# A change to a kernel

A Trainium2 kernel in Tile for eight cores. Each change is traced through the code before it is run; then its result is given, and at the end why.

## The inputs

From the reference program:

~~~python
kernel_name = 'mk_seq_preln_d2_jaxref_r8_9781be'
~~~

The reference program's inputs, by name, type and shape, before any split over the cores:

~~~text
L0_attn_x: bfloat16 [8, 256, 128]
L0_attn_Wqa: bfloat16 [128, 64]
L0_attn_Wqb: bfloat16 [64, 128]
L0_attn_Wkva: bfloat16 [128, 32]
L0_attn_Wkvb: bfloat16 [32, 64]
L0_attn_Wout: bfloat16 [128, 128]
L0_attn_bout: bfloat16 [128]
L0_ffn_W1: bfloat16 [8, 128, 512]
L0_ffn_b1: bfloat16 [8, 512]
L0_ffn_W2: bfloat16 [8, 512, 128]
L0_ffn_b2: bfloat16 [8, 128]
L0_ffn_gate_W: bfloat16 [128, 8]
L0_ffn_shared_W: bfloat16 [128, 128]
L0_ffn_shared_b: bfloat16 [128]
L0_ffn_gamma: bfloat16 [128]
L0_ffn_beta: bfloat16 [128]
L1_attn_norm_w: bfloat16 [128]
L1_attn_Wq: bfloat16 [128, 128]
L1_attn_Wk: bfloat16 [128, 128]
L1_attn_Wv: bfloat16 [128, 128]
L1_attn_Wo: bfloat16 [128, 128]
L1_attn_Wu: bfloat16 [128, 128]
L1_ffn_gate_w: bfloat16 [128, 8]
L1_ffn_gate_b: bfloat16 [8]
L1_ffn_w1: bfloat16 [8, 128, 512]
L1_ffn_b1: bfloat16 [8, 512]
L1_ffn_w2: bfloat16 [8, 512, 128]
L1_ffn_b2: bfloat16 [8, 128]
~~~

## The kernel

This version passes the check below. Parts that the changes do not touch are left out, as marked.

~~~python
import numpy as np
import ml_dtypes
from contextlib import ExitStack
import concourse.bass as bass
import concourse.tile as tile
from concourse import mybir
F32 = mybir.dt.float32
BF = mybir.dt.bfloat16
ALU = mybir.AluOpType
AF = mybir.ActivationFunctionType
AX = mybir.AxisListType
P = 128
def input_shard_spec():
    return {"L0_attn_x": (("core_a", "core_b", "hbm"), None, None)}
def _const_bf():
    i = np.arange(P)
    maskq = np.where(i[None, :] > i[:, None], -30000.0, 0.0)
    same = (i[:, None] // 32) == (i[None, :] // 32)
    cum = (same & (i[:, None] <= i[None, :])).astype(float)
    seg = ((i[:, None] // 32) == np.arange(4)[None, :]) / 32.0
    blk = ((i[:, None] // 8) == np.arange(16)[None, :]).astype(float)
    blk = np.repeat(blk[:, :, None], 9, axis=2).reshape(P, 144)
# ... lines 23 to 31 left out
    for k, v in parts.items():
        offs[k] = (o, o + v.shape[1])
        o += v.shape[1]
    arr = np.concatenate([v for v in parts.values()], axis=1).astype(ml_dtypes.bfloat16)
    return np.ascontiguousarray(arr), offs
# ... lines 37 to 50 left out
def kernel(tc, ins, outs):
    nc = tc.nc
    V, S, G, T, SY = nc.vector, nc.scalar, nc.gpsimd, nc.tensor, nc.sync
    ET = mybir.EngineType
# ... lines 55 to 62 left out
    with tc.tile_pool(name="sb", bufs=1) as sb, tc.tile_pool(name="wk", bufs=2) as wk, es:
        made = {}
        def st(shape, dt, name):
            if name not in made:
                made[name] = sb.tile(shape, dt, name=name)
            return made[name]
        ph_ = {"stack": None, "n": 0}
        def close_phase():
            if ph_["stack"] is not None:
                ph_["stack"].close()
                ph_["stack"] = None
        def phase(**tags):
            close_phase()
            ph_["n"] += 1
            ph_["stack"] = ExitStack()
            ph_["ps"] = ph_["stack"].enter_context(
                tc.tile_pool(name=f"ps{ph_['n']}", bufs=1, space=bass.MemoryType.PSUM, reuse_waits="tile"))
            ph_["tags"] = tags
        def bank(name, tag="b", dt=F32):
            return ph_["ps"].tile([P, 512 if dt == F32 else 1024], dt, name=name, tag=tag, bufs=ph_["tags"][tag])
# ... lines 83 to 92 left out
        SY.dma_start(out=wbs[64:96, 0:64], in_=ins["L0_attn_Wkvb"][:, :])
        cf = st([P, cf_np.shape[1]], F32, "cf")
        SY.dma_start(out=cf[:], in_=cf_d[:, :])
        boutb = st([P, P], BF, "boutb")
# ... lines 97 to 108 left out
        SY.dma_start(out=rows[:, 128:136], in_=ins["L1_ffn_gate_b"][:].unsqueeze(0))
        W1, W2, B2 = [], [], []
        for l in range(2):
            W1.append(st([P, 8, 512], BF, f"w1_{l}"))
            W2.append(st([P, 8, 4, P], BF, f"w2_{l}"))
            B2.append(st([8, P], BF, f"b2_{l}"))
        cb = st([P, cb_np.shape[1]], BF, "cb")
        lw = st([P, 5, P], BF, "lw")
        nw = st([P, 1], BF, "nw")
        gb = st([P, 2, P], BF, "gb")
        def load_ffn(l, n1, n2, nb2):
            SY.dma_start(out=B2[l][:], in_=ins[nb2][:, :])
            for h in range(2):
                e = slice(4 * h, 4 * h + 4)
                SY.dma_start(out=W1[l][:, e, :], in_=ins[n1][e].rearrange("e d f -> d e f"))
                SY.dma_start(out=W2[l][:, e], in_=ins[n2][e].rearrange("e (c p) o -> p e c o", p=P))
        load_ffn(0, "L0_ffn_W1", "L0_ffn_W2", "L0_ffn_b2")
        SY.dma_start(out=cb[:], in_=cb_d[:, :])
        SY.dma_start(out=gb[:, 0, :], in_=ins["L0_ffn_gamma"][:].partition_broadcast(P))
        SY.dma_start(out=gb[:, 1, :], in_=ins["L0_ffn_beta"][:].partition_broadcast(P))
        for i, k in enumerate(["Wq", "Wk", "Wv", "Wo", "Wu"]):
            SY.dma_start(out=lw[:, i, :], in_=ins["L1_attn_" + k][:, :])
        SY.dma_start(out=nw[:], in_=ins["L1_attn_norm_w"][:].unsqueeze(1))
        f1_gate = st([P, 8], BF, "f1_gate")
        SY.dma_start(out=f1_gate[:], in_=ins["L1_ffn_gate_w"][:, :])
        sel = st([8, 8 * P], BF, "sel")
        SY.dma_start(out=sel[:], in_=sel_d[:, :])
        load_ffn(1, "L1_ffn_w1", "L1_ffn_w2", "L1_ffn_b2")
        def c_(k):
            a, b = co[k]
            return cb[:, a:b]
        onesb = st([P, P], BF, "onesb")
        G.memset(onesb[:], 1.0)
        ones = onesb[0:1, :]
        identt = st([P, P], BF, "identt")
        G.affine_select(out=identt[:], in_=onesb[:], pattern=[[-1, P]], compare_op=ALU.is_equal, fill=0.0,
                        base=0, channel_multiplier=1)
        ident = identt[:]
        keep = st([P, P], BF, "keep")
        negj = st([P, P], BF, "negj")
        V.memset(negj[:], -1.0 / P)
        epst = st([P, 2], F32, "epst")
        V.memset(epst[:, 0:1], 1e-5)
        V.memset(epst[:, 1:2], 1e-11 / (1.0 + 1e-6))
        eps5, eps11 = epst[:, 0:1], epst[:, 1:2]
        S.preload_act_table_set("natural_log_exp_and_others")
        def stats_a(x, i, name):
            mv = st([P, 2, 2], F32, name + "mv")
            b6 = wk.tile([P, 6], F32, name=f"{name}b6{i}", tag="b6", bufs=4)
            V.bn_stats(out=b6[:], in_=x[:, i, :])
            V.bn_aggr(out=mv[:, i, :], in_=b6[:])
            return mv
        def stats_pair(x, name):
            mv = st([P, 2, 2], F32, name + "mv")
            b6 = [wk.tile([P, 6], F32, name=f"{name}b6{i}", tag="b6", bufs=4) for i in range(2)]
            for i in range(2):
                V.bn_stats(out=b6[i][:], in_=x[:, i, :])
            for i in range(2):
                V.bn_aggr(out=mv[:, i, :], in_=b6[i][:])
            return mv
        def rsqrt(mv, i, name, bias=None):
            rs = st([P, 2], F32, name + "rs")
            ln_ = st([P, 2], F32, name + "ln")
            S.activation(out=ln_[:, i], in_=mv[:, i, 1], func=AF.Ln, bias=eps5 if bias is None else bias)
            S.activation(out=rs[:, i], in_=ln_[:, i], func=AF.Exp, scale=-0.5)
            return rs
        ONE = [slice(0, 1), slice(1, 2)]
        def warm(n, tag="b", d=None):
            if d is None:
                ph_["w"] = ph_.get("w", 0) + 1
                d = bank(f"warm{ph_['w']}", tag)
            for _ in range(n):
                T.matmul(d[:], lhsT=ident, rhs=W1[0][:, 0, :], start=True, stop=True, skip_group_check=True)
            return d
        def transposes(name, srcs, tag="b"):
            pt = bank(name, tag, BF)
            for k, s_ in enumerate(srcs):
                T.transpose(out=pt[:, k * P:(k + 1) * P], in_=s_, identity=ident)
            return pt
        qb = st([P, 2, 16, 32], BF, "qb")
        kb = st([P, 2, 4, 32], BF, "kb")
        wc = st([96, 352], BF, "wc")
        vau = st([P, 2, 4, 9], BF, "vau")
        V.memset(wc[:], 0.0)
        V.memset(qb[:], 0.0)
        G.memset(kb[:], 0.0)
        G.memset(kb[:, :, :, 24:25], 1.0)
        G.memset(vau[:], 1.0)
        G.affine_select(out=keep[:], in_=onesb[:], pattern=[[1, P]], compare_op=ALU.is_ge, fill=0.0,
                        base=0, channel_multiplier=-1)
        keep64 = st([P, 64], BF, "keep64")
        for h in range(2):
            G.tensor_copy(out=keep64[64 * h:64 * h + 64, :], in_=keep[64 * h:64 * h + 64, 64 * h:64 * h + 64])
        pxt = transposes("pxt", [x0[:, 0, :], x0[:, 1, :]])
        xT = st([P, 256], BF, "xT")
        mv0 = [stats_a(x0, i, "a") for i in range(2)][0]
        S.copy(out=xT[:], in_=pxt[:, 0:256])
        pw = bank("pw")
        T.matmul(pw[:, 0:96], lhsT=ident, rhs=wa[:], start=True, stop=False)
        T.matmul(pw[:, 0:96], lhsT=negj[:], rhs=wa[:], start=False, stop=True)
        wah = st([P, 96], BF, "wah")
        wal = st([P, 96], BF, "wal")
        q4 = wbs[0:64, :].rearrange("p (g j d) -> p j g d", g=4, j=4)
        qd = wc[0:64, 0:128].rearrange("p (j g d) -> p j g d", j=4, g=4)
        qsd = wc[0:64, 160:288].rearrange("p (j g d) -> p j g d", j=4, g=4)
        k4 = wbs[64:96, 0:64].rearrange("p (g d two) -> p g d two", g=4, two=2)
        ksd = wc[64:96, 288:320].rearrange("p (g d) -> p g d", g=4)
        G.tensor_copy(out=qd, in_=q4)
        G.tensor_copy(out=wc[64:96, 128:160].rearrange("p (g d) -> p g d", g=4), in_=k4[:, :, :, 0])
        G.tensor_copy(out=wc[64:96, 320:352].rearrange("p (g d) -> p g d", g=4), in_=k4[:, :, :, 1])
        V.tensor_copy(out=wah[:], in_=pw[:, 0:96])
        V.tensor_copy(out=qsd[:, :, :, 0::2], in_=q4[:, :, :, 1::2])
        V.tensor_tensor(out=wal[:], in0=pw[:, 0:96], in1=wah[:], op=ALU.subtract)
        V.tensor_copy(out=qsd[:, :, :, 1::2], in_=q4[:, :, :, 0::2])
        V.tensor_copy(out=ksd[:, :, 0::2], in_=k4[:, :, 1::2, 0])
        V.tensor_copy(out=ksd[:, :, 1::2], in_=k4[:, :, 0::2, 0])
        pqa = bank("pqa")
        T.matmul(pqa[0:96, 0:256], lhsT=wah[:], rhs=xT[:], start=True, stop=False)
        T.matmul(pqa[0:96, 0:256], lhsT=wal[:], rhs=xT[:], start=False, stop=True)
        rs0 = rsqrt(mv0, slice(0, 2), "a")
        qah = st([96, 256], BF, "qah")
        qal = st([96, 256], BF, "qal")
        V.tensor_copy(out=qah[:], in_=pqa[0:96, 0:256])
        V.tensor_tensor(out=qal[:], in0=pqa[0:96, 0:256], in1=qah[:], op=ALU.subtract)
        cst = st([P, 2, 16], F32, "cst")
        rot = st([P, 2, 2, 160], F32, "rot")
        rr = st([P, 2, 160], F32, "rr")
        pqs = []
# ... lines 237 to 243 left out
        def rope_mul(i):
            V.tensor_tensor(
                out=rot[:, i].rearrange("p c (h d) -> p c h d", d=8),
                in0=pqs[i][:, 0:320].rearrange("p (c h d) -> p c h d", c=2, d=8),
                in1=cst[:, i, :].rearrange("p (c d) -> p c d", c=2).unsqueeze(2).to_broadcast([P, 2, 20, 8]),
                op=ALU.mult)
        def rope_add(i):
            V.tensor_tensor(out=rr[:, i], in0=rot[:, i, 0, :], in1=rot[:, i, 1, :], op=ALU.add)
            rq = rr[:, i, 0:128].rearrange("p (h d) -> p h d", d=8)
            rk = rr[:, i, 128:160].rearrange("p (h d) -> p h d", d=8)
            S.copy(out=kb[:, i, :, 0:16].rearrange("p h (c d) -> p h c d", c=2),
                   in_=rk.unsqueeze(2).to_broadcast([P, 4, 2, 8]))
            S.copy(out=qb[:, i, :, 0:24].rearrange("p h (c d) -> p h c d", c=3)[:, :, 0::2, :],
                   in_=rq.unsqueeze(2).to_broadcast([P, 16, 2, 8]))
            S.activation(out=vau[:, i, :, 0:8], in_=pqs[i][:, 320:352].rearrange("p (g d) -> p g d", g=4),
                         func=AF.Copy, scale=rs0[:, i:i + 1])
            return rq, rk
        def low_terms(i, rq, rk):
            V.tensor_tensor(out=kb[:, i, :, 16:24], in0=rk, in1=kb[:, i, :, 0:8], op=ALU.subtract)
            V.tensor_tensor(out=qb[:, i, :, 8:16], in0=rq, in1=qb[:, i, :, 0:8], op=ALU.subtract)
# ... lines 264 to 271 left out
        def q_transpose(name, with_k):
            pts = [bank(f"{name}{jj}", "b", BF) for jj in range(2)]
            pkt = bank(name + "k", "b", BF) if with_k else None
            for i in range(2):
                if with_k:
                    T.transpose(out=pkt[:, i * P:(i + 1) * P], in_=kb[:, i].rearrange("p g c -> p (g c)"), identity=ident)
                for j in range(4):
                    T.transpose(out=pts[j // 2][:, (j % 2) * 256 + i * P:(j % 2) * 256 + (i + 1) * P],
                                in_=qb[:, i, 4 * j:4 * j + 4, :].rearrange("p g c -> p (g c)"), identity=ident)
            if with_k:
                V.tensor_copy(out=kT[:], in_=pkt[:, 0:256])
            for jj in range(2):
                (S.copy if jj else V.tensor_copy)(
                    out=qT[:, 2 * jj:2 * jj + 2], in_=pts[jj][:, 0:512].rearrange("p (j t) -> p j t", j=2))
        q_transpose("qTp", True)
# ... lines 287 to 291 left out
        def attn0(check):
# ... lines 293 to 297 left out
            def scores(u):
# ... lines 299 to 301 left out
                if p < 2:
                    T.matmul(s2[:], lhsT=kT[r, 0:P], rhs=qT[r, 2 * p:2 * p + 2, :].rearrange("p j t -> p (j t)"),
                             start=True, stop=True)
                else:
                    T.matmul(s2[:], lhsT=kT[r, P:256], rhs=qT[r, :, P:256], start=True, stop=True)
                pT = pTs[u] = wk.tile([P, 512], BF, name=f"pT{p}{g}", tag="pT", bufs=12)
                S.activation(out=pT[:], in_=s2[:], func=AF.Exp, scale=float(8 ** -0.5))
                if p < 2:
                    v_ = pT[:].rearrange("p (j i t) -> p j i t", j=2, i=2)[:, :, 0, :]
                else:
                    v_ = pT[:].rearrange("p (j t) -> p j t", j=4)
                masks[u] = (v_, 2 if p < 2 else 4)
            def mask(u):
                v_, n = masks[u]
                kp = keep[:].unsqueeze(1).to_broadcast([P, n, P])
                if check:
                    V.tensor_tensor(out=v_, in0=v_, in1=kp, op=ALU.mult)
                else:
                    V.scalar_tensor_tensor(out=v_, in0=v_, scalar=1e30, in1=kp, op0=ALU.min, op1=ALU.mult)
            def values(u):
                p, g = u
                pT = pTs[u]
                first = u == (0, 0)
                for jj in range(2 if p < 2 else 4):
                    h = 4 * g + jj + (2 * p if p < 2 else 0)
                    if p < 2:
                        b = 2 * jj * P
                        T.matmul(o_ps[0][:, h, :], lhsT=pT[:, b:b + P], rhs=vau[:, 0, g, :],
                                 start=first and jj == 0, stop=True, skip_group_check=True)
                        T.matmul(o_ps[1][:, h, :], lhsT=pT[:, b + P:b + 256], rhs=vau[:, 0, g, :],
                                 start=first and jj == 0, stop=False, skip_group_check=True)
                    else:
                        T.matmul(o_ps[1][:, h, :], lhsT=pT[:, jj * P:(jj + 1) * P], rhs=vau[:, 1, g, :],
                                 start=False, stop=True, skip_group_check=True)
            rsum = st([P, 2, 16], F32, "rsum")
            ob = st([P, 2, P], BF, "ob")
# ... lines 338 to 340 left out
            def finish(i):
                V.tensor_tensor(out=ob[:, i, :].rearrange("p (h d) -> p h d", d=8), in0=o_ps[i][:, :, 0:8],
                                in1=rsum[:, i, :].unsqueeze(2).to_broadcast([P, 16, 8]), op=ALU.mult)
            def turn(i):
                pt = transposes(f"pot{i}", [ob[:, i, :]], "s")
                (V.tensor_copy if i else S.copy)(out=oT[:, i, :], in_=pt[:, 0:P])
            def project(i):
                px[i] = bank(f"px{i}", "s")
                T.matmul(px[i][:, 0:P], lhsT=oT[:, i, :], rhs=wout[:], start=True, stop=True)
            def residual(i):
                V.tensor_tensor(out=x1[:, i, :], in0=px[i][:, 0:P], in1=xp[:, i, :], op=ALU.add)
            U = units
# ... lines 353 to 375 left out
        def sums_ok():
            rsum = made["rsum"]
            ok = st([P, 2, 32], F32, "ok")
            rs_ = rsum[:].rearrange("p i h -> p (i h)")
            V.tensor_scalar(out=ok[:, 0], in0=rs_, scalar1=1e-30, scalar2=None, op0=ALU.is_gt)
            V.scalar_tensor_tensor(out=ok[:, 1], in0=rs_, scalar=1e30, in1=ok[:, 0], op0=ALU.is_lt, op1=ALU.mult)
            okb = st([P, 1], BF, "okb")
            V.tensor_reduce(out=okb[:], in_=ok[:, 1], axis=AX.X, op=ALU.min)
            return okb
        def count_ok(okb):
            pf = bank("pfl", "m")
            T.matmul(pf[0:1, 0:1], lhsT=okb[:], rhs=onesb[:, 0:1], start=True, stop=True)
            return pf
        def row_max():
# ... lines 390 to 392 left out
            for kind, (qi, ki) in enumerate([(0, 0), (1, 1), (1, 0)]):
                for g in range(4):
# ... lines 395 to 397 left out
                    if kind < 2:
                        T.matmul(o, lhsT=ident, rhs=maskb, start=True, stop=False, skip_group_check=True)
                    for j in range(4):
                        T.matmul(o[:, j, :], lhsT=qT[r, j, qi * P:(qi + 1) * P], rhs=kT[r, ki * P:(ki + 1) * P],
                                 start=(kind == 2), stop=True, skip_group_check=True)
                    V.tensor_reduce(out=mx[:, kind, g, :], in_=o, axis=AX.X, op=ALU.max)
            qb4 = qb[:].rearrange("p i (j g) c -> p i g j c", g=4)
# ... lines 405 to 409 left out
        def ffn_front(l, x, gate_w, mv, residual, fill, after_gate):
# ... lines 411 to 415 left out
            rs = st([P, 2], F32, f"f{l}rs")
            def evict(dst, pt, i):
                if l == 0:
                    V.tensor_copy(out=dst[:, i * P:(i + 1) * P], in_=pt[:, 0:P])
                else:
                    V.tensor_copy(out=dst[:].rearrange("p (q m) -> p q m", q=2)[:, :, 64 * i:64 * i + 64],
                                  in_=pt[:, 0:P].rearrange("p (m q) -> p q m", q=2))
            def norm(i):
                V.tensor_scalar(out=hh[:, i, :], in0=x[:, i, :], scalar1=mv[:, i, 0:1], scalar2=rs[:, i:i + 1],
                                op0=ALU.subtract, op1=ALU.mult)
            def norm_low(E, i):
                E.tensor_scalar(out=hf[:, i, :], in0=x[:, i, :], scalar1=mv[:, i, 0:1], scalar2=rs[:, i:i + 1],
                                op0=ALU.subtract, op1=ALU.mult)
                E.tensor_tensor(out=hl[:, i, :], in0=hf[:, i, :], in1=hh[:, i, :], op=ALU.subtract)
            rsqrt(mv, ONE[0], f"f{l}")
            if l == 0:
                residual(1)
            phase(y=2, h=5, m=1)
            stats_a(x, 1, f"f{l}")
            if l == 0:
                warm(4, "h")
                norm(0)
                pt = transposes(f"ph{l}0", [hh[:, 0, :]], "y")
                norm_low(G, 0)
            rsqrt(mv, ONE[1], f"f{l}")
            if l == 0:
                S.preload_act_table_set("gelu_and_others")
            if l == 1:
                warm(5, "h")
                norm(0)
                pt = transposes(f"ph{l}0", [hh[:, 0, :]], "y")
                norm_low(G, 0)
            norm(1)
            evict(hT, pt, 0)
            fill()
            evict(hT, transposes(f"ph{l}1", [hh[:, 1, :]], "y"), 1)
            pt = transposes(f"pl{l}0", [hl[:, 0, :]], "y")
            norm_low(V, 1)
            evict(hlT, pt, 0)
            early = [ffn_w1(l, hT, 0)]
            evict(hlT, transposes(f"pl{l}1", [hl[:, 1, :]], "y"), 1)
            top = st([P, 2, 8], F32, f"top{l}")
            lgs = st([P, 2, 8], F32, f"lgs{l}")
            def gate():
                pg = bank(f"pg{l}", "m")
                lg = pg[:, 0:16].rearrange("p (i e) -> p i e", i=2)
                for i in range(2):
                    c = slice(i * P, (i + 1) * P)
                    T.matmul(lg[:, i], lhsT=hT[:, c], rhs=gate_w[:], start=True, stop=False)
                    if l == 1:
                        T.matmul(lg[:, i], lhsT=ones, rhs=rows[:, 128:136], start=False, stop=False)
                    T.matmul(lg[:, i], lhsT=hlT[:, c], rhs=gate_w[:], start=False, stop=True)
                V.tensor_copy(out=lgs[:], in_=lg)
                for i in range(2):
                    V.max(out=top[:, i, :], in_=lgs[:, i])
            def after():
                after_gate(lgs, top)
            early.append(ffn_w1(l, hT, 1, after, gate))
            return hT, lgs, top, early
        def ffn_w1(l, hT, e, mid=None, between=None):
            hs = [wk.tile([P, 2, 256], BF, name=f"hE{l}{e}{a}", tag="hE", bufs=8) for a in range(2)]
            pHs = [None, None]
            def mm(a):
                pHs[a] = bank(f"pH{l}{e}{a}", "h")
                for k in range(2):
                    c = 2 * a + k
                    T.matmul(pHs[a][:, k * 256:(k + 1) * 256], lhsT=W1[l][:, e, c * P:(c + 1) * P], rhs=hT[:], start=True, stop=True)
            def act(a):
                for k in range(2):
                    b = b1T[:, l, 4 * e + 2 * a + k:4 * e + 2 * a + k + 1]
                    o = pHs[a][:, k * 256:(k + 1) * 256]
                    if l == 0 or a == 0 or e % 2 == 0:
                        S.activation(out=hs[a][:, k, :], in_=o, func=AF.Gelu if l == 0 else AF.Relu, bias=b)
                    else:
                        V.tensor_scalar(out=hs[a][:, k, :], in0=o, scalar1=b, scalar2=0.0, op0=ALU.add, op1=ALU.max)
            mm(0)
            if between is not None:
                between()
            mm(1)
            act(0)
            if mid is not None:
                mid()
            act(1)
            return hs
        def ffn_w2(l, e, hs, comb, acc, dst):
            py = [bank(f"py{l}{e}{i}", "y" if e < 5 else "h") for i in range(2)]
            runs = [(0, 3), (1, 3), (0, 4), (1, 4)] if e == 7 else [(0, 4), (1, 4)]
            done = [0, 0]
            for i, n in runs:
                for c in range(done[i], n):
                    T.matmul(py[i][:, 0:P], lhsT=hs[c // 2][:, c % 2, i * P:(i + 1) * P], rhs=W2[l][:, e, c, :],
                             start=(c == 0), stop=(c == 3))
                done[i] = n
            for i in range(2):
                V.scalar_tensor_tensor(out=dst[:, i, :], in0=py[i][:, 0:P], scalar=comb[:, i, e:e + 1],
                                       in1=acc[:, i, :], op0=ALU.mult, op1=ALU.add)
        def ffn_experts(l, hT, early, comb, first, acc, dst, hooks):
            hs = list(early)
            for e in range(8):
                for h in hooks.get(("v", e), ()):
                    h()
                ffn_w2(l, e, hs[e], comb, first if e == 0 else acc, dst if e == 7 else acc)
                for h in hooks.get(("p", e), ()):
                    h()
                if len(hs) < 8:
                    hs.append(ffn_w1(l, hT, len(hs)))
        def b2_hooks(l, comb, acc):
            cbf = st([P, 2, 8], BF, f"cbf{l}")
            cT = st([8, 256], BF, f"cT{l}")
            t = {}
            def a():
                V.tensor_copy(out=cbf[:], in_=comb[:])
            def b():
                t["p"] = bank(f"pct{l}", "m", BF)
                for i in range(2):
                    T.transpose(out=t["p"][0:8, i * P:(i + 1) * P], in_=cbf[:, i, :], identity=ident)
            def c():
                V.tensor_copy(out=cT[:], in_=t["p"][0:8, 0:256])
            def d():
                t["b"] = bank(f"pb{l}", "m")
                for i in range(2):
                    T.matmul(t["b"][:, i * P:(i + 1) * P], lhsT=cT[:, i * P:(i + 1) * P], rhs=B2[l][:], start=True, stop=True)
            def f():
                V.tensor_tensor(out=acc[:], in0=acc[:], in1=t["b"][:, 0:256].rearrange("p (i d) -> p i d", i=2), op=ALU.add)
            return {("v", 0): [a], ("p", 1): [b], ("v", 2): [c], ("p", 2): [d], ("v", 3): [f]}
        def ffn0(mv, residual, first):
            def fill():
                if first:
                    pb1 = bank("pb1", "h", BF)
                    for l in range(2):
                        T.transpose(out=pb1[:, l * 32:(l + 1) * 32], in_=b1s[:, l, :], identity=ident[0:32, 0:32])
                    V.tensor_copy(out=b1T[:].rearrange("p l c -> p (l c)"), in_=pb1[:, 0:64])
            dl = st([P, 2], F32, "dl")
            th = st([P, 2], F32, "th")
            w2m = st([P, 2], F32, "w2m")
            comb = st([P, 2, 8], F32, "comb0")
            m1 = st([P, 2, 8], F32, "m1")
            m2 = st([P, 2, 8], F32, "m2")
            def after_gate(lg, top):
                V.tensor_tensor(out=dl[:], in0=top[:, :, 0], in1=top[:, :, 1], op=ALU.subtract)
                S.activation(out=th[:], in_=dl[:], func=AF.Tanh, scale=0.5)
                for i in range(2):
                    V.tensor_scalar(out=m2[:, i], in0=lg[:, i], scalar1=top[:, i, 1:2], scalar2=None, op0=ALU.is_ge)
                V.tensor_scalar(out=w2m[:], in0=th[:], scalar1=-0.5, scalar2=0.5, op0=ALU.mult, op1=ALU.add)
                for i in range(2):
                    V.tensor_scalar(out=m1[:, i], in0=lg[:, i], scalar1=top[:, i, 0:1], scalar2=th[:, i:i + 1],
                                    op0=ALU.is_ge, op1=ALU.mult)
                for i in range(2):
                    V.scalar_tensor_tensor(out=comb[:, i], in0=m1[:, i], scalar=w2m[:, i:i + 1], in1=m2[:, i],
                                           op0=ALU.add, op1=ALU.mult)
            hT, lg, top, early = ffn_front(0, x1, f0_gate, mv, residual, fill, after_gate)
            psh = bank("psh", "m")
            for i in range(2):
                T.matmul(psh[:, i * P:(i + 1) * P], lhsT=hT[:, i * P:(i + 1) * P], rhs=f0_sw[:], start=True, stop=False)
                T.matmul(psh[:, i * P:(i + 1) * P], lhsT=ones, rhs=rows[:, 0:128], start=False, stop=True)
            sh = st([P, 2, P], F32, "sh")
            shh = st([P, 2, P], F32, "shh")
            S.activation(out=sh[:].rearrange("p i d -> p (i d)"), in_=psh[:, 0:256], func=AF.Gelu)
            V.tensor_scalar(out=shh[:], in0=sh[:], scalar1=0.5, scalar2=None, op0=ALU.mult)
            early.append(ffn_w1(0, hT, 2))
            acc = st([P, 2, P], F32, "acc0")
            x1b = st([P, 2, P], F32, "x1b")
            for i in range(2):
                G.tensor_tensor(out=x1b[:, i], in0=x1[:, i], in1=gb[:, 1, :], op=ALU.add)
            hooks = b2_hooks(0, comb, acc)
            if first:
                t = {}
                def sums():
                    t["ok"] = sums_ok()
                def count():
                    t["pf"] = count_ok(t["ok"])
                def store():
                    V.tensor_copy(out=flag[:], in_=t["pf"][0:1, 0:1])
                def lw_t():
                    t["lw"] = transposes("plw", [lw[:, k, :] for k in range(5)], "m")
                def lw_out():
                    V.tensor_copy(out=lwT[:].rearrange("p k d -> p (k d)"), in_=t["lw"][:, 0:640])
                    V.tensor_scalar(out=nwf[:], in0=nw[:], scalar1=(1.0 + 1e-6) ** -0.5, scalar2=None, op0=ALU.mult)
                for k, f in [(("v", 2), sums), (("p", 3), count), (("v", 4), store), (("p", 4), lw_t), (("v", 5), lw_out)]:
                    hooks.setdefault(k, []).append(f)
            ffn_experts(0, hT, early, comb, shh, acc, acc, hooks)
            warm(8, "h")
            S.preload_act_table_set("natural_log_exp_and_others")
            x2 = st([P, 2, P], F32, "x2")
            mv = stats_pair(acc, "o")
            for i in range(2):
                rs = rsqrt(mv, ONE[i], "o")
            def scaled(i):
                V.scalar_tensor_tensor(out=x2[:, i], in0=acc[:, i], scalar=mv[:, i, 0:1], in1=gb[:, 0, :],
                                       op0=ALU.subtract, op1=ALU.mult)
            def added(i):
                V.scalar_tensor_tensor(out=x2[:, i], in0=x2[:, i], scalar=rs[:, i:i + 1], in1=x1b[:, i],
                                       op0=ALU.mult, op1=ALU.add)
            return x2, scaled, added
        lwT = st([P, 5, P], BF, "lwT")
        nwf = st([P, 1], F32, "nwf")
        def attn1(x2, scaled, added):
            phase(a=4, b=3, l=1)
            z = st([P, 2, P], F32, "z")
            zb = st([P, 2, P], BF, "zb")
            xn = st([P, 2, P], BF, "xn")
            zT = st([P, 2, P], BF, "zT")
            xnT = st([P, 2, P], BF, "xnT")
            va2 = st([P, 2, 16, 9], BF, "va2")
            G.memset(va2[:], 1.0)
            scaled(0)
            scaled(1)
            added(0)
            added(1)
            mv = stats_pair(x2, "c")
            for i in range(2):
                rx = rsqrt(mv, ONE[i], "cx", eps11)
            rz = rsqrt(mv, slice(0, 2), "c")
            pts = []
            for i in range(2):
                V.tensor_scalar(out=xn[:, i], in0=x2[:, i], scalar1=mv[:, i, 0:1], scalar2=rx[:, i:i + 1],
                                op0=ALU.subtract, op1=ALU.mult)
                pts.append(transposes(f"pxn{i}", [xn[:, i]], "b"))
                if i == 0:
                    wt = warm(1, "a")
            for i in range(2):
                V.tensor_scalar(out=xnT[:, i], in0=pts[i][:, 0:P], scalar1=nwf[:, 0:1], scalar2=None, op0=ALU.mult)
            for i in range(2):
                V.tensor_scalar(out=zb[:, i], in0=x2[:, i], scalar1=mv[:, i, 0:1], scalar2=rz[:, i:i + 1],
                                op0=ALU.subtract, op1=ALU.mult)
                G.tensor_scalar(out=z[:, i], in0=x2[:, i], scalar1=mv[:, i, 0:1], scalar2=rz[:, i:i + 1],
                                op0=ALU.subtract, op1=ALU.mult)
            pqk = st([P, 2, 256], BF, "pqk")
            pps, exs, rls = [], [], []
            for i in range(2):
                pp = bank(f"pp{i}", "a")
                pps.append(pp)
                T.matmul(pp[:, 0:384], lhsT=xnT[:, i], rhs=lwT[:, 0:3].rearrange("p k d -> p (k d)"), start=True, stop=True)
                exs.append(wk.tile([P, 256], F32, name=f"ex{i}", tag="ex"))
                rls.append(wk.tile([P, 256], F32, name=f"rl{i}", tag="rl"))
                S.activation(out=exs[i][:], in_=pp[:, 0:256], func=AF.Exp)
                S.activation(out=rls[i][:], in_=pp[:, 0:256], func=AF.Relu)
            for i in range(2):
                S.copy(out=va2[:, i, :, 0:8], in_=pps[i][:, 256:384].rearrange("p (h d) -> p h d", d=8))
            pzt = transposes("pzt", [zb[:, 0], zb[:, 1]], "b")
            pm = bank("pm", "l")
            for i in range(2):
                T.matmul(pm[:, 4 * i:4 * i + 4], lhsT=zb[:, i], rhs=c_("seg"), start=True, stop=True)
                T.matmul(pm[:, 128 + i * P:128 + (i + 1) * P], lhsT=c_("cum"), rhs=zb[:, i], start=True, stop=True)
            S.copy(out=zT[:].rearrange("p i t -> p (i t)"), in_=pzt[:, 0:256])
            mst = st([P, 8], BF, "mst")
            def feature(i):
                V.scalar_tensor_tensor(out=pqk[:, i], in0=exs[i][:], scalar=1.0, in1=rls[i][:], op0=ALU.min, op1=ALU.add)
            qTf = st([P, 2, P], BF, "qTf")
            kTf = st([P, 2, P], BF, "kTf")
            qm = st([P, 2, 4, P], BF, "qm")
            hmv = c_("hm").rearrange("p (j t) -> p j t", j=4)
            vflat = [va2[:, i].rearrange("p h d -> p (h d)") for i in range(2)]
            sbr = st([P, 7, 144], BF, "sbr")
            sbk = st([P, 7, 144], BF, "sbk")
            def states(q):
                pst = bank(f"pst{q}", "b")
                nn = 3 if q < 2 else 1
                for n in range(3 * q, 3 * q + nn):
                    o = pst[:, (n % 3) * 144:(n % 3) * 144 + 144]
                    if n < 4:
                        m = 32 * (n + 1)
                        T.matmul(o, lhsT=pqk[0:m, 0, 128:256], rhs=vflat[0][0:m], start=True, stop=True)
                    else:
                        m = 32 * (n - 3)
                        T.matmul(o, lhsT=pqk[:, 0, 128:256], rhs=vflat[0], start=True, stop=False)
                        T.matmul(o, lhsT=pqk[0:m, 1, 128:256], rhs=vflat[1][0:m], start=False, stop=True)
                S.copy(out=sbr[:, 3 * q:3 * q + nn, :].rearrange("p n c -> p (n c)"), in_=pst[:, 0:nn * 144])
            def states_out(E, q):
                nn = 3 if q < 2 else 1
                E.tensor_tensor(out=sbk[:, 3 * q:3 * q + nn, :], in0=sbr[:, 3 * q:3 * q + nn, :],
                                in1=c_("blk").unsqueeze(1).to_broadcast([P, nn, 144]), op=ALU.mult)
            aT = [wk.tile([P, 2, 4, 64], BF, name=f"aT{g}", tag="aT", bufs=4) for g in range(4)]
            pas = {}
            def lin_scores():
                for g in range(4):
                    pas[g] = bank(f"pa{g}", "a")
                for i in range(2):
                    for h in range(2):
                        t = slice(64 * h, 64 * h + 64)
                        for g in range(4):
                            r = slice(32 * g, 32 * g + 32)
                            T.matmul(pas[g][t, i * 256:i * 256 + 256].rearrange("p (j t) -> p j t", j=4),
                                     lhsT=kTf[r, i, t], rhs=qm[r, i, :, t], start=True, stop=True,
                                     skip_group_check=True)
            k64 = keep64[:].unsqueeze(1).to_broadcast([P, 8, 64])
            def lin_evict(g):
                S.copy(out=aT[g][:].rearrange("p i j t -> p (i j) t"), in_=pas[g][:].rearrange("p (x t) -> p x t", t=64))
            def lin_mask(E, g, direct):
                dst = aT[g][:].rearrange("p i j t -> p (i j) t")
                src = pas[g][:].rearrange("p (x t) -> p x t", t=64) if direct else dst
                E.tensor_tensor(out=dst, in0=src, in1=k64, op=ALU.mult)
            feature(0)
            ptq, ptk = [None, None], [None, None]
            def q_mask(i):
                V.tensor_tensor(out=qm[:, i], in0=ptq[i][:, 0:P].unsqueeze(1).to_broadcast([P, 4, P]), in1=hmv, op=ALU.mult)
            def k_out(i):
                S.copy(out=kTf[:, i], in_=ptk[i][:, 0:P])
            pu = bank("pu", "a")
            def qk_pair(i, between=None):
                ptq[i] = transposes(f"ptq{i}", [pqk[:, i, 0:P]], "b")
                if between is not None:
                    between()
                ptk[i] = transposes(f"ptk{i}", [pqk[:, i, P:256]], "b")
            def u_rows():
                for i in range(2):
                    T.matmul(pu[:, i * P:(i + 1) * P], lhsT=zT[:, i], rhs=lwT[:, 4], start=True, stop=True)
                T.matmul(pu[:, 256:264], lhsT=lw[:, 4, :], rhs=mst[:], start=True, stop=True)
# ... lines 724 to 728 left out
            qk_pair(1, u_rows)
            warm(1, d=wt)
            k_out(1)
            q_mask(1)
# ... lines 733 to 742 left out
            L = st([P, 2, 9], F32, "L")
# ... lines 744 to 761 left out
            states(1)
            warm(4, "l")
            V.tensor_reduce(out=lm[:], in_=L[:], axis=AX.X, op=ALU.add)
            rec = st([P, 2], F32, "rec")
# ... lines 766 to 772 left out
            for i in range(2):
                T.transpose(out=pgt[0:8, i * P:(i + 1) * P], in_=gbf[:, i, :], identity=ident)
            gT = st([8, 256], BF, "gT")
            V.tensor_copy(out=gT[:], in_=pgt[0:8, 0:256])
# ... lines 777 to 787 left out
            def lin_values(i, groups):
                if pn[i] is None:
                    pn[i] = bank(f"pn{i}", "b")
                num = pn[i][:, 0:144]
                for c in [4 * g + j for g in groups for j in range(4)]:
                    for h in range(2):
                        t = slice(64 * h, 64 * h + 64)
                        T.matmul(num[t, 9 * c:9 * c + 9], lhsT=aT[c // 4][t, i, c % 4, :], rhs=va2[t, i, c, :],
                                 start=(c == 0), stop=False, skip_group_check=True)
                for h in range(2) if groups[-1] == 2 else ():
                    t = slice(64 * h, 64 * h + 64)
                    inter = 2 * (2 * i + h) - 1
                    if inter > 0:
                        T.matmul(num[t, :], lhsT=qTf[:, i, t], rhs=sbk[:, inter, :], start=False, stop=True,
                                 skip_group_check=True)
            def lin_den(i):
                nv = pn[i][:, 0:144].rearrange("p (h d) -> p h d", d=9)
                V.tensor_scalar(out=den[:, i], in0=nv[:, :, 8], scalar1=1e-6, scalar2=None, op0=ALU.add)
                V.reciprocal(out=den[:, i], in_=den[:, i])
            def lin_out(i):
                nv = pn[i][:, 0:144].rearrange("p (h d) -> p h d", d=9)
                V.tensor_tensor(out=ao[:, i].rearrange("p (h d) -> p h d", d=8), in0=nv[:, :, 0:8],
                                in1=den[:, i].unsqueeze(2).to_broadcast([P, 16, 8]), op=ALU.mult)
            def ao_out(i):
                pt = transposes(f"pat{i}", [ao[:, i]], "b")
                S.copy(out=aoT[:, i], in_=pt[:, 0:P])
# ... lines 814 to 817 left out
            def gate_rows(i, a, b):
                pG = bank(f"pG{a}", "a")
                for k in range(a, b):
                    n = order[k][1]
                    T.matmul(pG[:, (k - a) * P:(k - a + 1) * P], lhsT=sel[:, n * P:(n + 1) * P],
                             rhs=gT[:, i * P:(i + 1) * P], start=True, stop=True)
                S.copy(out=pgs[:, a:b, :].rearrange("p n t -> p (n t)"), in_=pG[:, 0:(b - a) * P])
                return i, a, b
            def gated(i, a, b):
                V.tensor_tensor(out=pg_sb[:, a:b, :], in0=pgs[:, a:b, :],
                                in1=qTf[:, i].unsqueeze(1).to_broadcast([P, b - a, P]), op=ALU.mult)
            r0_ = gate_rows(0, 0, 3)
            lin_values(0, (2,))
            r1_ = gate_rows(1, 3, 7)
            states(2)
            lin_values(1, (0, 3, 1, 2))
            r2_ = gate_rows(1, 7, 10)
            lin_den(0)
            gated(*r0_)
            lin_out(0)
            states_out(V, 2)
            gated(*r1_)
            lin_den(1)
            gated(*r2_)
            lin_out(1)
            x3 = st([P, 2, P], F32, "x3")
            t3 = st([P, 2, P], F32, "t3")
            pxr = [None, None]
            pxa = [None, None]
            def project(i, a, b):
                pxr[i] = bank(f"pxr{i}", "a")
                for k in range(a, b):
                    n = order[k][1]
                    T.matmul(pxr[i][:, 0:P], lhsT=pg_sb[:, k, :],
                             rhs=sbk[:, n, :].rearrange("p (h d) -> p h d", d=9)[:, :, 0:8], start=(k == a), stop=(k == b - 1))
            def attend(i):
                pxa[i] = bank(f"pxa{i}", "a")
                T.matmul(pxa[i][:, 0:P], lhsT=aoT[:, i], rhs=lwT[:, 3], start=True, stop=True)
            def residual(i):
                V.scalar_tensor_tensor(out=x3[:, i], in0=pxa[i][:, 0:P], scalar=gcur[:, i:i + 1], in1=t3[:, i],
                                       op0=ALU.mult, op1=ALU.add)
            project(0, 0, 3)
            ao_out(0)
            project(1, 3, 10)
            ao_out(1)
            attend(0)
            attend(1)
            for i in range(2):
                V.tensor_tensor(out=t3[:, i], in0=pxr[i][:, 0:P], in1=xg[:, i], op=ALU.add)
            residual(0)
            residual(1)
            mv3 = stats_a(x3, 0, "f1")
            return x3, mv3, residual
        mine = st([P, 2, P], BF, "mine")
        def ffn1(x3, mv, residual):
            x3b = st([P, 2, P], BF, "x3b")
            acc = st([P, 2, P], F32, "acc1")
            x3p = st([P, 2, P], F32, "x3p")
            mask = st([P, 2, 8], F32, "mask1")
            def after_gate(lg, top):
                for i in range(2):
                    V.tensor_scalar(out=mask[:, i], in0=lg[:, i], scalar1=top[:, i, 1:2], scalar2=None, op0=ALU.is_ge)
            def fill():
                G.tensor_copy(out=x3b[:], in_=x3[:])
                warm(1, "h")
            hT, lg, top, early = ffn_front(1, x3, f1_gate, mv, residual, fill, after_gate)
            perm = c_("perm").rearrange("p (a q m) -> p a q m", a=2, q=2)
            pb = bank("pperm", "m")
            for q in range(2):
                for a in range(2):
                    T.matmul(pb[:, q * P:(q + 1) * P], lhsT=perm[:, a, q, :], rhs=x3b[:, a, :], start=(a == 0), stop=(a == 1))
            S.copy(out=x3p[:], in_=pb[:, 0:256].rearrange("p (i d) -> p i d", i=2))
            early.append(ffn_w1(1, hT, 2))
            ffn_experts(1, hT, early, mask, x3p, acc, mine, b2_hooks(1, mask, acc))
        mvr = attn0(True)
        ffn1(*attn1(*ffn0(*mvr, True)))
        close_phase()
        rv = nc.values_load(flag[0:1, 0:1], min_val=0, max_val=P)
        with tc.If(rv < P):
            row_max()
            ffn1(*attn1(*ffn0(*attn0(False), False)))
            close_phase()
        every = st([P, 8, 256], BF, "every")
        with tc.collective(replica_groups=[list(range(8))], shared_outs=[every[:]], sems=1) as cc:
            (recv,) = cc.sems
            inc = cc.remote_dma_broadcast_einops(every[:], mine[:].rearrange("p i d -> p (i d)"), remote_sem=recv,
                                                 repeat="R p f -> S p R f")
            cc.wait_inc(recv, inc, acquire=[every[:]])
        SY.dma_start(out=out.rearrange("b (p q) d -> p b (q d)", q=2), in_=every[:])
~~~

## The check

Each version is built for the chip and then run in the instruction-level simulator with its race detector on. The run must end, and the outputs must be finite and agree with the reference within bounds. A version can fail by a data race, a semaphore race, a deadlock, NaN or inf, wrong values, a read of memory that it has not written, or a refusal by the build. The simulator fills memory that was never written with NaN and refuses most reads of bytes that still belong to an earlier tile. Tile gives a tile its slot at its first write; tiles of one tag take their slots in the order in which the code first writes them, while other ready work may be reordered; a deadlock over slots is found when the kernel is built.

## Change 1, to the kernel above

~~~diff
--- before.py
+++ after.py
@@ -173,12 +173,13 @@
             S.activation(out=rs[:, i], in_=ln_[:, i], func=AF.Exp, scale=-0.5)
             return rs
         ONE = [slice(0, 1), slice(1, 2)]
-        def warm(n, tag="b", d=None):
+        def warm(n, tag="b", d=None, after=None):
             if d is None:
                 ph_["w"] = ph_.get("w", 0) + 1
                 d = bank(f"warm{ph_['w']}", tag)
+            w = ident if after is None else after.bitcast(BF)
             for _ in range(n):
-                T.matmul(d[:], lhsT=ident, rhs=W1[0][:, 0, :], start=True, stop=True, skip_group_check=True)
+                T.matmul(d[0:w.shape[-1], :], lhsT=w, rhs=W1[0][:, 0, :], start=True, stop=True, skip_group_check=True)
             return d
         def transposes(name, srcs, tag="b"):
             pt = bank(name, tag, BF)
@@ -484,7 +485,7 @@
                 for k in range(2):
                     b = b1T[:, l, 4 * e + 2 * a + k:4 * e + 2 * a + k + 1]
                     o = pHs[a][:, k * 256:(k + 1) * 256]
-                    if l == 0 or a == 0 or e % 2 == 0:
+                    if l == 0 or a == 0 or e not in (1, 3, 5):
                         S.activation(out=hs[a][:, k, :], in_=o, func=AF.Gelu if l == 0 else AF.Relu, bias=b)
                     else:
                         V.tensor_scalar(out=hs[a][:, k, :], in0=o, scalar1=b, scalar2=0.0, op0=ALU.add, op1=ALU.max)
@@ -498,16 +499,20 @@
             act(1)
             return hs
         def ffn_w2(l, e, hs, comb, acc, dst):
-            py = [bank(f"py{l}{e}{i}", "y" if e < 5 else "h") for i in range(2)]
+            if e < 6:
+                yb = bank(f"py{l}{e}", "y")
+                py = [yb[:, i * P:(i + 1) * P] for i in range(2)]
+            else:
+                py = [bank(f"py{l}{e}{i}", "h")[:, 0:P] for i in range(2)]
             runs = [(0, 3), (1, 3), (0, 4), (1, 4)] if e == 7 else [(0, 4), (1, 4)]
             done = [0, 0]
             for i, n in runs:
                 for c in range(done[i], n):
-                    T.matmul(py[i][:, 0:P], lhsT=hs[c // 2][:, c % 2, i * P:(i + 1) * P], rhs=W2[l][:, e, c, :],
+                    T.matmul(py[i], lhsT=hs[c // 2][:, c % 2, i * P:(i + 1) * P], rhs=W2[l][:, e, c, :],
                              start=(c == 0), stop=(c == 3))
                 done[i] = n
             for i in range(2):
-                V.scalar_tensor_tensor(out=dst[:, i, :], in0=py[i][:, 0:P], scalar=comb[:, i, e:e + 1],
+                V.scalar_tensor_tensor(out=dst[:, i, :], in0=py[i], scalar=comb[:, i, e:e + 1],
                                        in1=acc[:, i, :], op0=ALU.mult, op1=ALU.add)
         def ffn_experts(l, hT, early, comb, first, acc, dst, hooks):
             hs = list(early)
@@ -594,7 +599,7 @@
                 for k, f in [(("v", 2), sums), (("p", 3), count), (("v", 4), store), (("p", 4), lw_t), (("v", 5), lw_out)]:
                     hooks.setdefault(k, []).append(f)
             ffn_experts(0, hT, early, comb, shh, acc, acc, hooks)
-            warm(8, "h")
+            warm(3, "h")
             S.preload_act_table_set("natural_log_exp_and_others")
             x2 = st([P, 2, P], F32, "x2")
             mv = stats_pair(acc, "o")
@@ -620,6 +625,8 @@
             G.memset(va2[:], 1.0)
             scaled(0)
             scaled(1)
+            wt = bank("warmA", "a")
+            warm(6, d=wt, after=made["ors"][:])
             added(0)
             added(1)
             mv = stats_pair(x2, "c")
@@ -632,7 +639,7 @@
                                 op0=ALU.subtract, op1=ALU.mult)
                 pts.append(transposes(f"pxn{i}", [xn[:, i]], "b"))
                 if i == 0:
-                    wt = warm(1, "a")
+                    warm(1, d=wt)
             for i in range(2):
                 V.tensor_scalar(out=xnT[:, i], in0=pts[i][:, 0:P], scalar1=nwf[:, 0:1], scalar2=None, op0=ALU.mult)
             for i in range(2):
@@ -657,6 +664,7 @@
             for i in range(2):
                 T.matmul(pm[:, 4 * i:4 * i + 4], lhsT=zb[:, i], rhs=c_("seg"), start=True, stop=True)
                 T.matmul(pm[:, 128 + i * P:128 + (i + 1) * P], lhsT=c_("cum"), rhs=zb[:, i], start=True, stop=True)
+            warm(1, d=wt)
             S.copy(out=zT[:].rearrange("p i t -> p (i t)"), in_=pzt[:, 0:256])
             mst = st([P, 8], BF, "mst")
             def feature(i):
@@ -879,7 +887,6 @@
                     V.tensor_scalar(out=mask[:, i], in0=lg[:, i], scalar1=top[:, i, 1:2], scalar2=None, op0=ALU.is_ge)
             def fill():
                 G.tensor_copy(out=x3b[:], in_=x3[:])
-                warm(1, "h")
             hT, lg, top, early = ffn_front(1, x3, f1_gate, mv, residual, fill, after_gate)
             perm = c_("perm").rearrange("p (a q m) -> p a q m", a=2, q=2)
             pb = bank("pperm", "m")
~~~

### Trace

1. The hunks, in order.
- `warm` gains `after`. The weights become `ident`, or `after.bitcast(BF)`, and the output is `d[0:w.shape[-1], :]`.
- `act` in `ffn_w1`: for l=1, a=1, e=7 moves from VectorE to ScalarE.
- `ffn_w2`: for e<6 one `y` bank holds both halves, at columns 0:128 and 128:256. For e=6 and 7 there are two `h` banks each.
- `ffn0` tail: `warm(8, "h")` becomes `warm(3, "h")`.
- `attn1`: `wt` is now `bank("warmA", "a")`, with six matmuls weighted by `made["ors"]`. The later `wt = warm(1, "a")` becomes `warm(1, d=wt)`.
- Another `warm(1, d=wt)` follows the `pm` matmuls.
- `ffn1.fill` loses `warm(1, "h")`.

2. Shapes in `warm`. With `after=None`, `ident` is [128,128], so `d[0:128, :]` is the old output. With `ors`, a [128,2] fp32 tile is read as [128,4] bf16, so the stationary operand has K=128 and M=4, the moving operand is [128,512], and the output is `d[0:4, :]`: one bank of 512 fp32 columns. Both operands are bf16 in SBUF and the output is fp32 in PSUM. The shape is legal.

3. Is `made["ors"]` present and written? `rsqrt(mv, ONE[i], "o")` makes `rs = st([P, 2], F32, name + "rs")`, hence "ors". The loop `for i in range(2)` in `ffn0` writes columns 0 and 1 through `S.activation(out=rs[:, i], ..., func=AF.Exp, scale=-0.5)`. `attn1` is called with the result of `ffn0`, so the name exists and all 8 bytes per partition are written before the read. The wait on ScalarE is a tracked dependency. No unwritten read here.

4. What values does the bitcast give? Each fp32 value splits into two bf16 numbers. The high half is a truncation of the value, finite and positive. The low half is the lower 16 mantissa bits, read as a sign, eight exponent bits and seven fraction bits. It is inf or NaN when bits 14 to 7 are all ones, which covers 256 of 65536 patterns, or 1 in 256.

5. How many low halves are there? 128 partitions × 2 columns give 256 per core. They are `Exp(-0.5 * Ln(var + 1e-5))` in fp32. The Trainium skill's ScalarE page says that the result comes from three fp32 FMAs, so nothing rounds the low bits away. The variances are per token, so these bits are effectively arbitrary. One core escapes with chance (255/256)^256, about 0.37. `input_shard_spec` splits `L0_attn_x` over core_a, core_b and hbm, so the eight cores hold different tokens. All 2048 low halves escape with chance about 0.0003.

6. What does one bad half do? Column m of the stationary operand feeds output row m, with rows 1 and 3 taking the low halves. A NaN weight makes all 512 sums of that row NaN. An inf weight gives inf, or NaN against a zero or against terms of opposite sign. So `T.matmul(d[0:w.shape[-1], :], lhsT=w, ...)` reads non-finite weights and writes non-finite values to `wt`, on nearly any draw.

7. Does it reach an output? The next `warm(1, d=wt)` uses `ident` with `start=True`, which overwrites all 128 rows. No printed line reads `wt`, so the final output is not touched by it. The non-finite value exists on the way only. The check lists NaN or inf as a failure, and whether an unread scratch value trips it depends on the simulator looking at each instruction's data.

8. Slots of tag `a` (four). First writes go `warmA`, `pp0`, `pp1`, then `pu` in `u_rows`: four banks. The last printed use of `wt` is `warm(1, d=wt)` after `qk_pair(1, u_rows)`, ahead of any further `a` tile in the printed call order. `pp0` and `pp1` are released after their Exp, Relu and copy readers. Some lines between are left out (724 to 728), but `wt` already lived over that stretch. No cycle follows from the printed lines.

9. Two groups in one `y` bank. For e=0 the runs are `[(0, 4), (1, 4)]`: four matmuls on columns 0:128, then `start=True` on columns 128:256. The skill's PSUM page states that `first_mm` clears the bank's bits but not its data. Group 0 has finished all four by then, so its sum stands. The same holds for e=3 and e=5. The interleaved run at e=7, which would lose a partial sum in a shared bank, takes `bank(f"py{l}{e}{i}", "h")`, one bank per half. This closes.

10. Could VectorE read half 0 while TensorE writes half 1 of that bank? Both runs are issued before the `V.scalar_tensor_tensor` loop, and Tile serializes a same-bank pair of two engines within one tile. No collision.

11. Slots of tags `y` and `h`. In `y` (two), the transposes come first, then one bank per expert for e=0 to 5, each released by its two VectorE reads. In `h` (five), three early `ffn_w1` calls are followed by one call per expert until `len(hs)` is 8, at e=4. Experts 6 and 7 then write four `h` banks after every `pH`, and `warm(3, "h")` takes the next. Each earlier tile's readers are independent of later `h` tiles, so no deadlock.

12. The rest. Expert 7 on ScalarE computes Relu with the same bias, equal to add then max with 0. Dropping the `h` warm tile in `fill` removes an unread write and nothing waits on it. The extra `warm(1, d=wt)` after `pm` is a same-engine overwrite in queue order.

13. Weighing. Slots, banks, groups and dependencies close. The one fault that remains is the fp32 reciprocal root reinterpreted as bf16 weights: infinities or NaN enter the matmul and the `warmA` bank almost surely on some core. The doubt is that nothing reads that bank, so a check of outputs alone would let it pass. The forecast is a non-finite value met on the way, at the six matmuls weighted by `ors`.

Verdict before the run: it produces NaN or inf (chance of passing: 36 in 100).

### Result

The version produced NaN or inf.

~~~text
concourse.bass_interp.WorkerFailure: Worker process crashed during simulation: 1 (exit code 1), 4 (exit code 1), 5 (exit code 1), 6 (exit code 1), 7 (exit code 1), 8 (exit code 1)
Worker 1 raised bass_rust.NonfiniteError: the PE array's copy of I-742's weights has 1 nan elements, 0.1953125%
(The other workers' errors are in this exception's `raised`, and on stderr.)
~~~

## Trying a fix

Steps 4 to 6 found this fault: `after.bitcast(BF)` feeds the low halves of `made["ors"]` to TensorE. The message's 0.1953125% is 1 of 512 weights, 128 partitions × 4 columns. A repair can pass only the finite high halves, the odd columns, and keep the dependency.

~~~diff
--- before.py
+++ after.py
@@ -178,5 +178,5 @@
                 ph_["w"] = ph_.get("w", 0) + 1
                 d = bank(f"warm{ph_['w']}", tag)
-            w = ident if after is None else after.bitcast(BF)
+            w = ident if after is None else after.bitcast(BF)[:, 1::2]
             for _ in range(n):
                 T.matmul(d[0:w.shape[-1], :], lhsT=w, rhs=W1[0][:, 0, :], start=True, stop=True, skip_group_check=True)
~~~

Odd bf16 columns hold sign, exponent and top fraction bits of each positive, bounded root, so both weights per partition are finite. The matmuls still wait for `ors`, and the output shrinks to two rows. The new risk is a step of two in the stationary operand, starting 2 bytes in, which element alignment allows. No slot or bank count changes. The larger doubt is a fault later in the run that the early stop hid; the trace found none. Chance of passing: 88 in 100.

The patched version passed the check.

The pass confirms that the odd columns are finite weights here and that the build and simulator accept the step of two; the patched version was not run on a chip. It cures the fault: the six matmuls still read `ors`, and no order is added. It gives up only two of the four output rows of unread scratch. The other hunks passed together, so none is proven alone. The one printed call with `after` is mended.

## Why change 1 failed

The rule comes from the message: the simulator refuses non-finite values in the array's copy of a plain matmul's weights, even for scratch work. Before the change, `warm` always used `lhsT=ident`, whose entries are 0 and 1.

On a chip (not run) no printed output would change, since no printed line reads `wt` and the next `warm(1, d=wt)` overwrites it with `start=True`.

The trace in hindsight. Steps 4 and 5 decided it, and their numbers hold when recounted: 256 of 65536 patterns, 256 low halves per core, (255/256)^256 about 0.37, and its eighth power about 0.0003. Six workers crashed, against about five expected, which fits step 5's guess that the low bits are arbitrary, although only worker 1's message is printed.

One detail of step 6 is false: "rows 1 and 3 taking the low halves". The low half of an fp32 word lies at the lower address, so it is bf16 element 0 or 2, and the low halves feed rows 0 and 2. The forecast does not turn on it, but a repair does: the patched version keeps the odd columns, and its pass bears this out.

Step 7's doubt is settled: the weights themselves are inspected, so the output bank need not be read. Step 8 rested partly on left-out lines, as it said. The first run reached the simulator, so the build had found no deadlock over slots. Worker 1 stopped at the matmuls that read `ors`, which wait for the first `ffn0` sums, so its shared `y` banks for l=0 had already been used without a raised error; those for l=1 had not, and no output had been compared. The patched version's pass covers both in the simulator.

To carry over. When a dummy matmul takes live fp32 data as bf16 weights to time it, check whether the bytes are converted or bitcast: the low halves of fp32 values can be NaN or inf, and the simulator refuses such weights even when the result is never read.
